# A change to a kernel

A Trainium2 kernel in raw Bass. Each change is traced through the code before it is run; then its result is given, and at the end why.

## The inputs

From the reference program:

~~~python
kernel_name = 'mk_gnn_resnorm_d1_gnn_r8_fbd0d4'
_drawn_inputs = setup_inputs
def setup_inputs(seed: int=0):
    np.random.seed(seed)
    _w = jnp.asarray
    def _rec_inputs():
        import jax
        import jax.numpy as jnp
        _gk = jax.random.key(seed)
        x = -0.0002117 + 1 * jax.random.normal(jax.random.fold_in(_gk, 1), (1250, 1024), jnp.float32)
        src = jax.random.randint(jax.random.fold_in(_gk, 2), (40000,), 0, 1250, jnp.int32)
        dst = jnp.minimum((1250 * jax.random.uniform(jax.random.fold_in(_gk, 3), (40000,)) ** 2.0).astype(jnp.int32), 9999)
        _o = jnp.argsort(dst, stable=True)
        src = src[_o]
        dst = dst[_o]
        return (x, src, dst)
    x, src, dst = _rec_inputs()
    def _L0_gnn_setup():
        import jax, jax.numpy as jnp
        import numpy as np
        N_NODES = 3125
        N_EDGES = 50000
        D = 1024
        def _sage_layer(h, edge_src, edge_dst, deg_inv, W_self, W_neigh, b):
            msg = h[edge_src]
            agg = jax.ops.segment_sum(msg, edge_dst, num_segments=h.shape[0])
            mean = agg * deg_inv[:, None]
            return h @ W_self + mean @ W_neigh + b
        key = jax.random.key(seed)
        ks = jax.random.split(key, 8)
        s = 1.0 / np.sqrt(D)
        return {'x': jax.random.normal(ks[0], (N_NODES, D), dtype=jnp.float32), 'edge_src': jax.random.randint(ks[1], (N_EDGES,), 0, N_NODES, dtype=jnp.int32), 'edge_dst': jax.random.randint(ks[2], (N_EDGES,), 0, N_NODES, dtype=jnp.int32), 'W_self0': jax.random.normal(ks[3], (D, D), dtype=jnp.float32) * s, 'W_neigh0': jax.random.normal(ks[4], (D, D), dtype=jnp.float32) * s, 'b0': jnp.zeros((D,), dtype=jnp.float32), 'W_self1': jax.random.normal(ks[5], (D, D), dtype=jnp.float32) * s, 'W_neigh1': jax.random.normal(ks[6], (D, D), dtype=jnp.float32) * s, 'b1': jnp.zeros((D,), dtype=jnp.float32)}
    _L0_gnn_all = _L0_gnn_setup()
    _L0_gnn_in = {k: v for k, v in _L0_gnn_all.items() if k in ('W_self0', 'W_neigh0', 'b0', 'W_self1', 'W_neigh1', 'b1')}
    del _L0_gnn_all
    return {'x': x, 'src': src, 'dst': dst, 'L0_gnn_W_self0': _L0_gnn_in['W_self0'], 'L0_gnn_W_neigh0': _L0_gnn_in['W_neigh0'], 'L0_gnn_b0': _L0_gnn_in['b0'], 'L0_gnn_W_self1': _L0_gnn_in['W_self1'], 'L0_gnn_W_neigh1': _L0_gnn_in['W_neigh1'], 'L0_gnn_b1': _L0_gnn_in['b1']}
def setup_inputs(seed=0):
    import zlib
    import numpy as np
    out = dict(_drawn_inputs(seed))
    spreads = {'L0_gnn_b0': (0.0, 0.1), 'L0_gnn_b1': (0.0, 0.1)}
    factors = {}
    for name, (base, spread) in spreads.items():
        noise = np.random.default_rng([zlib.crc32(name.encode()), seed]).standard_normal(out[name].shape)
        drawn = base * np.exp(spread * noise) if base else spread * noise
        out[name] = jnp.asarray(drawn.astype(out[name].dtype))
    for name, factor in factors.items():
        out[name] = (out[name] * factor).astype(out[name].dtype)
    return out
~~~

## The kernel

This version passes the check below. Parts that the changes do not touch are left out, as marked.

~~~python
from contextlib import ExitStack
import concourse.bass as bass
from concourse import mybir
ALU = mybir.AluOpType
ACT = mybir.ActivationFunctionType
AX = mybir.AxisListType
F32 = mybir.dt.float32
F16 = mybir.dt.float16
I32 = mybir.dt.int32
U16 = mybir.dt.uint16
RMAX = bass.bass_isa.ReduceOp.max
P = 128
WIN = 24
CK = 2
GR = 2
RING = 4
HOT = 8
ZK = 2 * P
def gnn_kernel(nc, x, src, dst, Wn0, Ws0, b0, Wn1, Ws1, b1, out):
    N, D = x.shape
    E = src.shape[0]
    TP = 125
    JT = N // TP
    KT = D // P
    HD = D // 2
    GE = CK * TP
    NG = E // GE
    NWIN = -(-N // WIN)
    NPAD = NWIN * WIN
    HN = JT * WIN
    assert N == TP * JT and D == P * KT and E == GE * NG and HD <= 512 and HN <= 512
    CH = [420, 420, N - 840]
    CO = [0, 420, 840]
    DEG = (6, 7, 2)
    SELF = (4, 5, 3)
    BLK = JT * P
    RE = GR * GE
    NR = NG // GR
    GT = NG // JT
    EARLY = HOT
    LATE = NG - EARLY - (JT - 1) * GT
    GK = GT // KT
    IT = JT // 2
    SAME = 7
    assert GT == GK * KT and GT % HOT == 0 and LATE % HOT == 0 and 0 < LATE <= GT and NR * RE == E and SAME * GE <= 2048 - 2 * (GE - 1) + GE
    with ExitStack() as ctx:
        def sb(name, shape, dt):
            return ctx.enter_context(nc.sbuf_tensor(name, shape, dt))
        def sem(name):
            return ctx.enter_context(nc.semaphore(name))
# ... lines 51 to 53 left out
        ws = sb("ws", [P, KT + 1, 2, D], F16)
        A = sb("A", [P, JT, NPAD], U16)
# ... lines 56 to 70 left out
        S = sb("S", [P, 64], F32)
        nwin_i = sb("nwin_i", [1, 2], I32)
        SG = sb("SG", [P, 2, GR], F32)
# ... lines 74 to 77 left out
        ps = ctx.enter_context(nc.psum_tensor("ps", [P, 8, 512], F32))
# ... lines 79 to 84 left out
        AF = A[:].bitcast(F16)
        A32 = A[:].bitcast(I32)
        QH = HOT * CK * HN
# ... lines 88 to 104 left out
        def raw(w, k, n=1):
            return w[:, k + 1:k + 1 + n].rearrange("p k h d -> p k (h d)").bitcast(F32)
        def bank(b, n=2):
            return ps[:, b:b + n, :].rearrange("p b c -> p (b c)")
        col = {}
        def c(name, rows=P):
            i = col.setdefault(name, len(col))
            assert i < 64, name
            return S[0:rows, i:i + 1]
        edges_in = sem("edges_in")
        x_in = [sem(f"x_in{j}") for j in range(JT)]
        wn0_in = [sem(f"wn0_in{k}") for k in range(KT // 2)]
        w_in = {n: sem(f"{n}_in") for n in ("ws0", "wn1", "ws1")}
        b0_in = sem("b0_in")
        b1_in = sem("b1_in")
        consts_ready = sem("consts_ready")
        A_zeroed = sem("A_zeroed")
        dve_step = sem("dve_step")
        pool_step = sem("pool_step")
        edges_float = sem("edges_float")
        edges_turned = sem("edges_turned")
        edges_diag = sem("edges_diag")
        edges_spread = sem("edges_spread")
        table_ready = sem("table_ready")
# ... lines 129 to 133 left out
        sums_done = sem("sums_done")
# ... lines 135 to 138 left out
        scale_ready = sem("scale_ready")
# ... lines 140 to 142 left out
        w_high = sem("w_high")
        w_low = sem("w_low")
# ... lines 145 to 170 left out
        WN = {"wn0": (wn, ws, Wn0), "ws0": (ws, ws, Ws0), "wn1": (wn, wn, Wn1), "ws1": (ws, ws, Ws1)}
        ORDER = ["x", "wn0", "b0", "ws0", "wn1", "h", "ws1"]
        SPLIT = ["wn0", "ws0", "wn1", "ws1"]
        MC = {"x": 0} | {n: JT + KT * m for m, n in enumerate(SPLIT)}
        def load_weights(eng, name):
            _, buf, dram = WN[name]
            d = dram.rearrange("(k p) d -> p k d", p=P)
            for k in range(0, KT, 2):
                landed = wn0_in[k // 2] if name == "wn0" else w_in[name]
                eng.dma_start(raw(buf, k, 2), d[:, k:k + 2, :]).then_inc(landed, 16)
        def apart(eng):
            eng.sem_inc(passed, 1)
        @block.sync
        def _(sp):
            sp.dma_start(eraw[:, 0, :], dst.rearrange("(g e) -> g e", e=RE)).then_inc(edges_in, 16)
            sp.dma_start(eraw[:, 1, :], src.rearrange("(g e) -> g e", e=RE)).then_inc(edges_in, 16)
            for j in range(JT):
                sp.dma_start(xraw[0:TP, j, :], x[j * TP:(j + 1) * TP, :]).then_inc(x_in[j], 16)
            load_weights(sp, "wn0")
            sp.dma_start(b0c[:], b0.rearrange("(f p) -> p f", p=P), allow_slow_non_contiguous=True).then_inc(b0_in, 16)
            sp.wait_ge(w_low, KT)
            load_weights(sp, "ws0")
            sp.wait_ge(panel_ready, 2 * JT)
# ... lines 194 to 196 left out
            sp.wait_ge(panel_ready, 3 * JT)
            sp.dma_start(b1bc, b1.rearrange("(a d) -> a d", a=1).to_broadcast([TP, D])).then_inc(b1_in, 16)
            def rows(i):
                for r in range(2):
                    t = 2 * i + r
                    if not isinstance(i, int) or i >= 1:
                        sp.wait_ge(y_part, t - 1)
                    sp.dma_start(xres[r], x[bass.ds(t * TP, TP), :]).then_inc(x_again[r], 16)
# ... lines 205 to 208 left out
        def _(pool):
            own = [0]
            def link(ins):
                own[0] += 1
                ins.then_inc(pool_step, 1)
                pool.wait_ge(pool_step, own[0])
            link(pool.memset(ones[:], 1.0))
            link(pool.memset(ones16[:], 1.0))
# ... lines 217 to 221 left out
            pool.iota(iota_q[:], [[1, HN]], base=0, channel_multiplier=0,
                      allow_small_or_imprecise_dtypes=True).then_inc(consts_ready, 1)
            pool.memset(A32, 0).then_inc(A_zeroed, 1)
            pool.wait_ge(table_ready, 1)
            nwin = pool.value_load(nwin_i[0:1, 0:1], min_val=1, max_val=NWIN)
            def add(s, r, first, base):
                if not first:
                    pool.wait_ge(counts_added, s)
                pool.wait_ge(counts_copied, s + 1)
                apart(pool)
                a = A32[0:TP, :, bass.ds(base, WIN // 2)]
                pool.tensor_tensor(a, a, stage32[0:TP, r], ALU.add).then_inc(counts_added, 1)
            def ring(i):
                _, bases = nc.values_load_multi_w_load_instructions(
                    base_i[0:1, bass.ds(RING * i, RING)], engines=[pool.engine], min_val=0,
                    max_val=(NPAD - WIN) // 2, skip_runtime_bounds_check_because="clamped where it is computed")
                for r in range(RING):
                    add(RING * i + r, r, isinstance(i, int) and i == 0 and r == 0, bases[r])
            def spread(n):
                pool.wait_ge(maxes_ready, n + 1)
                pool.partition_all_reduce(c("all" + ORDER[n]), c("max" + ORDER[n]), P, RMAX).then_inc(max_spread, 1)
            spread(0)
            pool.wait_ge(A_zeroed, 1)
            for i in range(EARLY // RING):
                ring(i)
            spread(1)
            spread(2)
            with pool.Fori(EARLY // RING, (EARLY + 4 * GT) // RING) as i:
                ring(i)
            spread(3)
            with pool.Fori((EARLY + 4 * GT) // RING, NG // RING) as i:
                ring(i)
            with pool.If(nwin > 1):
                with pool.Fori(1, nwin) as w:
                    with pool.Fori(0, NG // RING) as i:
                        for r in range(RING):
                            add(w * NG + RING * i + r, r, False, w * (WIN // 2))
            for n in range(4, 7):
                spread(n)
            pool.wait_ge(b1_in, 16)
            def residual(i):
                for r in range(2):
                    pool.wait_ge(x_again[r], 16 * (i + 1))
                    pool.tensor_tensor(xres[r], xres[r], b1bc, ALU.add).then_inc(xb_ready, 1)
            with pool.Fori(0, IT) as i:
                residual(i)
        @block.tensor
        def _(pe):
# ... lines 270 to 277 left out
            pe.matmul(ps[:, 5, 0:2 * NG], ones[0:NR, :], eb.rearrange("p a g h -> p (a g h)"), start=True,
                      stop=True).then_inc(edges_spread, 1)
            def count(s, r, slot, banks):
                pe.wait_ge(onehots_made, s + 1)
                if not (isinstance(s, int) and s < banks):
                    pe.wait_ge(counts_copied, s - banks + 1)
                for k in range(CK):
                    ins = pe.matmul(ps[0:TP, 8 - banks + r, 0:HN], lohot[0:TP, slot, k, 0:TP],
                                    qhot[0:TP, slot, k, :],
                                    start=(k == 0), stop=(k == CK - 1))
                ins.then_inc(counts_ready, 1)
            for s in range(EARLY):
                count(s, s % 2, s % HOT, 2)
            for j in range(JT):
                pe.wait_ge(x_in[j], 16)
                if j == 2:
                    pe.wait_ge(table_ready, 1)
                if j >= 3:
                    pe.wait_ge(panel_out, j - 2)
                for k in range(KT):
                    b, o = divmod(k * P, 512)
                    ins = pe.transpose(ps[:, 2 * (j % 3) + b, o:o + TP], xraw[0:TP, j, k * P:(k + 1) * P],
                                       ident[0:TP, 0:TP])
                ins.then_inc(panel_ready, 1)
            def panel(i, r, lhs, w, layer):
                t = 2 * i + r
                pe.wait_ge(panel_out, (1 + layer) * JT + t - 1)
                if layer == 1 and isinstance(t, int) and t == 1:
                    pe.wait_ge(pre_ready, 3 * KT)
                for k in range(KT):
                    if layer == 0:
                        for g in range(k * GK, (k + 1) * GK):
                            if not (isinstance(t, int) and t == JT - 1 and g >= LATE):
                                count(EARLY + t * GT + g, g % RING, g % HOT, RING)
                        if isinstance(i, int) and t == 0:
                            pe.wait_ge(w_low, k + 1)
                    elif isinstance(i, int) and t == 0:
                        pe.wait_ge(h_low, 3 * (k + 1))
                    for a, bs in ((0, (0, 1)), (1, (0,))):
                        for b in bs:
                            for half in range(2):
                                ins = pe.matmul(ps[0:TP, 2 * r + half, :], lhs(a, k, t),
                                                w[:, k, b, half * HD:(half + 1) * HD],
                                                start=(k == 0 and a == 0 and b == 0),
                                                stop=(k == KT - 1 and a == 1))
                ins.then_inc(panel_ready, 1)
            def node_tiles(lhs, w, layer):
                for r in range(2):
                    panel(0, r, lhs, w, layer)
                with pe.Fori(1, IT - 1 + layer) as i:
                    for r in range(2):
                        panel(i, r, lhs, w, layer)
                if layer == 0:
                    for r in range(2):
                        panel(IT - 1, r, lhs, w, layer)
# ... lines 333 to 336 left out
            with pe.If(nwin > 1):
                with pe.Fori(1, nwin) as w:
                    with pe.Fori(0, NG // HOT) as i:
                        for r in range(HOT):
                            count(w * NG + HOT * i + r, r % RING, r, RING)
            def self_part(f, n):
                if not isinstance(f, int):
                    pe.wait_ge(pre_ready, 3 * f + n - 2)
                for k in range(KT):
                    for a, b in ((0, 0), (0, 1), (1, 0)):
                        pe.matmul(ps[:, SELF[n], 0:CH[n]], ws[:, k, a, bass.ds(f * P, P)],
                                  xT[b][:, k, CO[n]:CO[n] + CH[n]],
                                  start=(k == 0 and a == 0 and b == 0), stop=(k == KT - 1 and a == 1))
            def neighbour_part(f, n):
                for j in range(JT):
                    for a in range(2):
                        ins = pe.matmul(ps[:, n, 0:CH[n]], zflat[0:TP, bass.ds((2 * f + 2 + a) * BLK + j * P, P)],
                                        AF[0:TP, j, CO[n]:CO[n] + CH[n]],
                                        start=(j == 0 and a == 0), stop=(j == JT - 1 and a == 1))
                ins.then_inc(unit_ready, 1)
            pe.wait_ge(w_low, 2 * KT)
            pe.wait_ge(counts_copied, nwin * NG)
            for n in range(3):
                if n == 2:
                    pe.wait_ge(panel_out, 2 * JT)
                self_part(0, n)
            pe.wait_ge(A_ready, 1)
# ... lines 364 to 378 left out
            with pe.Fori(1, KT) as f:
                for n in range(3):
                    self_part(f, n)
                    neighbour_part(f, n)
            pe.wait_ge(w_low, 3 * KT)
            pe.wait_ge(pre_ready, 3 * KT - 1)
            node_tiles(lambda a, k, t: zh[:, k, a, bass.ds(t * TP, TP)], wn, 1)
            pe.wait_ge(w_low, 4 * KT)
            def tile(i, r, first):
                t = 2 * i + r
                g = 4 * (1 - r)
# ... lines 390 to 415 left out
        def _(act):
            def take(s, r, banks):
                act.wait_ge(counts_ready, s + 1)
                if not (isinstance(s, int) and s < RING):
                    act.wait_ge(counts_added, s - RING + 1)
                act.activation(stage[0:TP, r], ps[0:TP, 8 - banks + r % banks, 0:HN].rearrange("p (j w) -> p j w", j=JT),
                               ACT.Copy).then_inc(counts_copied, 1)
            act.wait_ge(consts_ready, 2)
            for j in range(JT):
                act.wait_ge(x_in[j], 16)
                act.activation(unread[0:TP], xraw[0:TP, j, :], ACT.Abs,
                               accum_out=mx[0:TP, j:j + 1]).then_inc(sums_done, 1)
                act.wait_ge(sums_done, j + 1)
            for s in range(EARLY):
                take(s, s % RING, 2)
            act.wait_ge(scale_ready, 1)
            for j in range(JT):
                act.wait_ge(panel_ready, j + 1)
                act.activation(xT[0][:, :, j * TP:(j + 1) * TP],
                               bank(2 * (j % 3)).rearrange("p (k n) -> p k n", n=P)[:, :, 0:TP],
                               ACT.Copy, scale=c("s_x")).then_inc(high_ready, 1)
                if j in (2, 4, 6, 7):
                    n = (2, 4, 6, 7).index(j)
                    act.wait_ge(wn0_in[n], 16)
                    act.activation(wn[:, KT, 0, :], raw(ws, 2 * n + 1).rearrange("p k d -> p (k d)"), ACT.Abs,
                                   accum_out=mx[:, MC["wn0"] + 2 * n + 1:MC["wn0"] + 2 * n + 2]).then_inc(sums_done, 1)
                    act.wait_ge(sums_done, JT + n + 1)
            def split(name, k):
                n = SPLIT.index(name)
                if name != "wn0":
                    act.wait_ge(w_low, n * KT + k)
                w, wr, _ = WN[name]
                act.activation(w[:, bass.ds(k, 1), 0, :].rearrange("p k d -> p (k d)"),
                               wr[:, bass.ds(k + 1, 1)].rearrange("p k h d -> p (k h d)").bitcast(F32),
                               ACT.Copy, scale=c("s_" + name)).then_inc(w_high, 1)
            def z0out(a, t):
                return zh[0:TP, 1:KT + 1, a, bass.ds(t * P, P)]
            def row_sums(k):
                act.wait_ge(w_in["ws0"], 16 * KT // 2)
                act.activation(wn[:, KT, 0, :], raw(ws, k).rearrange("p k d -> p (k d)"), ACT.Abs,
                               accum_out=mx[:, MC["ws0"] + k:MC["ws0"] + k + 1]).then_inc(sums_done, 1)
                act.wait_ge(sums_done, JT + KT // 2 + k + 1)
            def panels(i, layer, splits=None, sums=False):
                for r in range(2):
                    t = 2 * i + r
                    for g in range(GT):
                        if layer == 0 and isinstance(t, int) and t == 0 and g % GK == 0:
                            for k in range(0 if g == 0 else g // GK + 1, min(g // GK + 2, KT)):
                                split("wn0", k)
                        if layer == 0 and not (isinstance(t, int) and t == JT - 1 and g >= LATE):
                            take(EARLY + t * GT + g, g % RING, RING)
                        if splits == "ws0":
                            if isinstance(t, int) and t == JT - 1:
                                if g in (3, 5, 7):
                                    split(splits, KT - 3 + g // 2 - 1)
                            elif g == 7:
                                split(splits, t - 4)
                        elif splits and g in (3, 9):
                            split(splits, 4 * i - 8 + 2 * r + g // 6)
                        if sums and g % 4 == 3:
                            row_sums(4 * r + g // 4)
                    act.wait_ge(panel_ready, (1 + layer) * JT + t + 1)
                    p = bank(2 * r)[0:TP]
                    if layer == 0:
                        act.activation(z0out(0, t), p.rearrange("p (f c) -> p f c", f=KT), ACT.Copy,
                                       scale=2.0 ** -13).then_inc(high_ready, 1)
                    else:
                        act.activation(z1[0][:, bass.ds(t, 1), :].rearrange("p j d -> p (j d)"), p, ACT.Copy,
                                       scale=c("s_z1", TP)).then_inc(high_ready, 1)
            act.wait_ge(scale_ready, 2)
            panels(0, 0)
            panels(1, 0, sums=True)
            act.wait_ge(scale_ready, 3)
            with act.Fori(2, 4) as i:
                panels(i, 0, "ws0")
# ... lines 491 to 499 left out
            def unit(f, n):
                v = 3 * f + n
                act.wait_ge(pre_ready, v + 1)
                apart(act)
                act.activation(h32[:, n, 0:CH[n]], pre[:, n, 0:CH[n]], ACT.Relu,
                               bias=b0h[:, bass.ds(f, 1)]).then_inc(h32_ready, 1)
                act.wait_ge(h32_ready, v + 1)
                act.activation(zflat[:, bass.ds(2 * f * BLK + CO[n], CH[n])], h32[:, n, 0:CH[n]],
                               ACT.Copy).then_inc(h_high, 1)
            with act.Fori(0, 3) as f:
                for n in range(3):
                    unit(f, n)
            act.wait_ge(scale_ready, 4)
            with act.Fori(3, KT - 1) as f:
                for n in range(3):
# ... lines 515 to 517 left out
            for n in range(3):
                unit(KT - 1, n)
            act.wait_ge(scale_ready, 5)
            with act.Fori(0, 2) as i:
                panels(i, 1)
            act.wait_ge(scale_ready, 6)
            with act.Fori(2, 4) as i:
                panels(i, 1, "ws1")
            panels(4, 1)
            def finish(i, r, first):
                t = 2 * i + r
                act.wait_ge(var_ready, t + 1)
                act.activation(ln[0:TP, r, 1:2], ln[0:TP, r, 0:1], ACT.Sqrt).then_inc(std_ready, 1)
                act.wait_ge(shift_ready, t + 1)
                if not first:
                    act.wait_ge(o_stored[r], 16 * i)
                act.activation(obuf[r], ybuf[r], ACT.Identity, bias=ln[0:TP, r, 3:4],
                               scale=ln[0:TP, r, 2:3]).then_inc(o_ready, 1)
                act.wait_ge(o_ready, t + 1)
                act.dma_start(out[bass.ds(t * TP, TP), :], obuf[r]).then_inc(o_stored[r], 16)
# ... lines 538 to 545 left out
        def _(dve):
            own = [0]
            def link(ins):
                own[0] += 1
                ins.then_inc(dve_step, 1)
                dve.wait_ge(dve_step, own[0])
# ... lines 552 to 570 left out
            R = 1.5 * 2.0 ** 23
# ... lines 572 to 592 left out
            link(dve.tensor_scalar(base, base, fl[:, 6:7], None, ALU.mult))
            dve.tensor_scalar(base_i[:], basebc[0:1], 0.5, None, ALU.mult).then_inc(table_ready, 1)
            def find_q(step):
                bb = basebc[0:TP].rearrange("p (g h c) -> p h c g", h=GR, c=1).to_broadcast([TP, GR, CK, NR])
                qv = q[0:TP]
                step(dve.tensor_tensor(qv.rearrange("p (h c) g -> p h c g", h=GR),
                                       dv.rearrange("p (h c) g -> p h c g", h=GR), bb, ALU.subtract))
                step(dve.tensor_scalar(tmp, qv, 0.0, None, ALU.is_ge))
                step(dve.scalar_tensor_tensor(tmp, qv, float(WIN), tmp, ALU.is_lt, ALU.mult))
                step(dve.tensor_tensor(qv, qv, hiv, ALU.add))
                step(dve.tensor_tensor(qv, qv, tmp, ALU.mult))
                step(dve.tensor_scalar(qv, qv, -1.0, None, ALU.add))
            tmp = inside[0:TP]
            find_q(link)
            def onehots(s, r, row):
                if not (isinstance(s, int) and s < HOT):
                    dve.wait_ge(counts_ready, s - HOT + 1)
                for k in range(CK):
                    b = (r % GR) * CK + k
                    dve.tensor_scalar(lohot[0:TP, r, k, :], iota_lo[0:TP, :], lo[0:TP, b, bass.ds(row, 1)],
                                      None, ALU.is_equal)
                    ins = dve.tensor_scalar(qhot[0:TP, r, k, :], iota_q[0:TP, :], q[0:TP, b, bass.ds(row, 1)],
                                            None, ALU.is_equal)
                ins.then_inc(onehots_made, 1)
            def pow2(name, source):
                link(dve.tensor_scalar(c("t_" + name), source, 2.0 ** -40, None, ALU.max))
                link(dve.tensor_scalar(c("p_" + name).bitcast(I32), c("t_" + name).bitcast(I32), 0x7F800000, None,
                                       ALU.bitwise_and))
                link(dve.reciprocal(c("r_" + name), c("p_" + name)))
            def scale(name):
                n = ORDER.index(name)
                dve.wait_ge(max_spread, n + 1)
                pow2(name, c("all" + name))
                ins = dve.tensor_scalar(c("s_" + name), c("r_" + name), 8192.0, None, ALU.mult)
                own[0] += 1
                ins.then_inc(dve_step, 1)
                dve.wait_ge(dve_step, own[0])
            def signal(s):
                dve.sem_inc(s, 1)
            def tensor_max(name, n, cols):
                dve.tensor_reduce(c("max" + name), mx[:, cols:cols + n], AX.X, ALU.max).then_inc(maxes_ready, 1)
            def wmax(name, k):
                dve.wait_ge(w_in[name], 16 * KT // 2)
                dve.tensor_reduce(mx[:, bass.ds(MC[name] + k // 2, 1)],
                                  WN[name][1][:, bass.ds(k + 1, 2)].rearrange("p k h d -> p (k h d)").bitcast(F32),
                                  AX.X, ALU.max, apply_absolute_value=True).then_inc(max_done, 1)
            def lsplit(name, k):
                n = SPLIT.index(name)
                dve.wait_ge(w_high, n * KT + k + 1)
                w, wr, _ = WN[name]
                dve.scalar_tensor_tensor(w[:, bass.ds(k, 1), 1, :].rearrange("p k d -> p (k d)"),
                                         wr[:, bass.ds(k + 1, 1)].rearrange("p k h d -> p (k h d)").bitcast(F32),
                                         c("s_" + name),
                                         w[:, bass.ds(k, 1), 0, :].rearrange("p k d -> p (k d)"),
                                         ALU.mult, ALU.subtract).then_inc(w_low, 1)
            def xlow(j):
                dve.wait_ge(high_ready, j + 1)
                dve.scalar_tensor_tensor(xT[1][:, :, j * TP:(j + 1) * TP],
                                         bank(2 * (j % 3)).rearrange("p (k n) -> p k n", n=P)[:, :, 0:TP],
                                         c("s_x"), xT[0][:, :, j * TP:(j + 1) * TP],
                                         ALU.mult, ALU.subtract).then_inc(panel_out, 1)
            def ahead(s0, n):
                for s in range(s0, s0 + n):
                    onehots(s, s % HOT, s // GR)
            def max_wn0(n):
                dve.wait_ge(wn0_in[n], 16)
                dve.tensor_reduce(mx[:, MC["wn0"] + 2 * n:MC["wn0"] + 2 * n + 1],
                                  raw(ws, 2 * n).rearrange("p k d -> p (k d)"),
                                  AX.X, ALU.max, apply_absolute_value=True).then_inc(max_done, 1)
            ahead(0, EARLY)
            dve.wait_ge(sums_done, JT)
            tensor_max("x", JT, 0)
            ahead(EARLY, 2)
            scale("x")
            signal(scale_ready)
            for j in range(JT):
                xlow(j)
                for n in {1: (0,), 3: (1,), 5: (2, 3)}.get(j, ()):
                    max_wn0(n)
                if j == 6:
                    dve.wait_ge(max_done, KT // 2)
                    dve.wait_ge(sums_done, JT + KT // 2)
                    tensor_max("wn0", KT, MC["wn0"])
                    dve.wait_ge(b0_in, 16)
                    dve.tensor_reduce(c("maxb0"), b0c[:], AX.X, ALU.max,
                                      apply_absolute_value=True).then_inc(maxes_ready, 1)
            ahead(EARLY + 2, HOT - 2)
            scale("wn0")
            signal(scale_ready)
            def low(t, r, layer):
                dve.wait_ge(high_ready, (1 + layer) * JT + t + 1)
                p = bank(2 * r)[0:TP]
                if layer == 0:
                    dve.scalar_tensor_tensor(zh[0:TP, 1:KT + 1, 1, bass.ds(t * P, P)],
                                             p.rearrange("p (f c) -> p f c", f=KT), 2.0 ** -13,
                                             zh[0:TP, 1:KT + 1, 0, bass.ds(t * P, P)],
                                             ALU.mult, ALU.subtract).then_inc(panel_out, 1)
                else:
                    dve.scalar_tensor_tensor(z1[1][:, bass.ds(t, 1), :].rearrange("p j d -> p (j d)"), p,
                                             c("s_z1", TP), z1[0][:, bass.ds(t, 1), :].rearrange("p j d -> p (j d)"),
                                             ALU.mult, ALU.subtract).then_inc(panel_out, 1)
            def nothing(i, m):
                pass
            def z_tile(i, r, extra=nothing):
                t = 2 * i + r
                first = isinstance(t, int) and t == 0
                for g in range(GT):
                    if first and g % GK == 0:
                        lsplit("wn0", g // GK)
                    if not (first and g % GK or isinstance(t, int) and t == JT - 1 and g >= LATE):
                        n = HOT + g // GK if first else g
                        onehots(EARLY + t * GT + n, n % HOT, EARLY // GR + t * (GT // GR) + n // GR)
                    if g == 6 and not first:
                        low(t - 1, 1 - r, 0)
                    if g % 2:
                        extra(t, g)
            for t in range(4):
                z_tile(t // 2, t % 2)
            dve.wait_ge(sums_done, JT + KT // 2 + KT)
            tensor_max("ws0", KT, MC["ws0"])
            scale("ws0")
            signal(scale_ready)
            def split_ws0(t, g):
                if isinstance(t, int) and t == JT - 1:
                    if g >= GT - 6:
                        lsplit("ws0", KT - 3 + (g - GT + 6) // 2)
                elif g == 11:
                    lsplit("ws0", t - 4)
            with dve.Fori(2, 4) as i:
                for r in range(2):
                    z_tile(i, r, split_ws0)
            for r in range(2):
                z_tile(JT // 2 - 1, r, split_ws0)
            def groups(i, extra):
                for r in range(2):
                    if not (isinstance(i, int) and i == 0 and r == 0):
                        low(2 * i + r - 1, 1 - r, 1)
                    for m in range(2):
                        extra(i, 2 * r + m)
            nwin = dve.value_load(nwin_i[0:1, 0:1], min_val=1, max_val=NWIN)
            with dve.If(nwin > 1):
                with dve.Fori(1, nwin) as w:
                    dve.wait_ge(onehots_made, w * NG)
                    n_step = [0]
                    def step(ins):
                        n_step[0] += 1
                        ins.then_inc(win_step, 1)
                        dve.wait_ge(win_step, (w - 1) * 7 + n_step[0])
# ... lines 741 to 746 left out
            def mul(o, a, b, f=1.0):
                link(dve.scalar_tensor_tensor(c(o), c(a), f, c(b), ALU.mult, ALU.mult))
            link(dve.tensor_tensor(c("pw"), c("p_wn0"), c("p_ws0"), ALU.add))
            mul("bound", "p_x", "pw", 4.0)
            dve.wait_ge(max_spread, ORDER.index("b0") + 1)
            link(dve.tensor_tensor(c("bound"), c("bound"), c("allb0"), ALU.add))
            pow2("h", c("bound"))
# ... lines 754 to 759 left out
            low(JT - 1, 1, 0)
            dve.wait_ge(counts_added, nwin * NG)
            dve.tensor_copy(AF[0:TP], A[0:TP]).then_inc(A_ready, 1)
            dve.wait_ge(deg_ready, 1)
            link(dve.tensor_scalar(dinvT[0:TP], ps[0:TP, 6, 0:JT], 1.0, None, ALU.max))
            link(dve.reciprocal(dinvT[0:TP], dinvT[0:TP]))
            dve.tensor_tensor(dp, dinvT[0:TP].rearrange("p (j a) -> p j a", a=1).to_broadcast([TP, JT, TP]),
                              ident[0:TP, 0:TP].rearrange("p (a n) -> p a n", a=1).to_broadcast([TP, JT, TP]),
                              ALU.mult).then_inc(dinv_diag, 1)
            for n in range(3):
                m = min(4, JT - 4 * n) * TP
# ... lines 771 to 774 left out
            def hlow(f, n):
                dve.wait_ge(h_high, 3 * f + n + 1)
                dve.tensor_tensor(zflat[:, bass.ds((2 * f + 1) * BLK + CO[n], CH[n])], h32[:, n, 0:CH[n]],
                                  zflat[:, bass.ds(2 * f * BLK + CO[n], CH[n])], ALU.subtract).then_inc(h_low, 1)
                dve.tensor_reduce(hmx[:, bass.ds(3 * f + n, 1)], h32[:, n, 0:CH[n]], AX.X,
                                  ALU.max).then_inc(hmax_done, 1)
            def unit(f, n):
                v = 3 * f + n
                dve.wait_ge(unit_ready, v + 1)
                dve.tensor_tensor(pre[:, n, 0:CH[n]], ps[:, n, 0:CH[n]], dinvbc[:, CO[n]:CO[n] + CH[n]],
                                  ALU.mult).then_inc(dsum, 1)
                dve.wait_ge(dsum, v + 1)
                dve.scalar_tensor_tensor(pre[:, n, 0:CH[n]], ps[:, SELF[n], 0:CH[n]], c("cs"), pre[:, n, 0:CH[n]],
                                         ALU.mult, ALU.add).then_inc(pre_ready, 1)
            def units(f):
                for n in range(3):
                    unit(f, n)
                    if n:
                        hlow(f, n - 1)
                    elif not (isinstance(f, int) and f == 0):
                        hlow(f - 1, 2)
# ... lines 796 to 800 left out
            dve.wait_ge(max_done, 2 * (KT // 2))
            tensor_max("wn1", KT // 2, MC["wn1"])
            scale("wn1")
            signal(scale_ready)
            with dve.Fori(3, KT - 1) as f:
                units(f)
                for k in range(2):
                    lsplit("wn1", 2 * f - 6 + k)
            units(KT - 1)
            hlow(KT - 1, 2)
            dve.wait_ge(hmax_done, 3 * KT)
            dve.tensor_reduce(c("maxh"), hmx[:], AX.X, ALU.max).then_inc(maxes_ready, 1)
            dve.wait_ge(max_spread, ORDER.index("h") + 1)
            pow2("hs", c("allh"))
            link(dve.tensor_scalar(c("s_z1"), c("r_hs"), 2.0 ** -10, None, ALU.mult))
# ... lines 816 to 820 left out
            groups(1, lambda i, m: wmax("ws1", 2 * m))
            dve.wait_ge(max_done, 3 * (KT // 2))
            tensor_max("ws1", KT // 2, MC["ws1"])
            scale("ws1")
            signal(scale_ready)
            mul("cs1", "p_h", "p_ws1", 2.0 ** -27)
            with dve.Fori(2, 4) as i:
                groups(i, lambda i, m: lsplit("ws1", 4 * i - 8 + m))
            groups(4, nothing)
            low(JT - 1, 1, 1)
            def finish(i, r, first):
                t = 2 * i + r
                g = 4 * (1 - r)
                y = ybuf[r]
                dve.wait_ge(xb_ready, t + 1)
                dve.wait_ge(out_ready, t + 1)
                if not first:
                    dve.wait_ge(o_ready, t - 1)
                dve.scalar_tensor_tensor(y, bank(g + 2)[0:TP], dinvT[0:TP, bass.ds(t, 1)], xres[r],
                                         ALU.mult, ALU.add).then_inc(y_part, 1)
                dve.wait_ge(y_part, t + 1)
                dve.scalar_tensor_tensor(y, bank(g)[0:TP], c("cs1", TP), y, ALU.mult, ALU.add).then_inc(y_ready, 1)
                dve.wait_ge(y_ready, t + 1)
                for h in range(2):
                    ins = dve.bn_stats(st[0:TP, r, 6 * h:6 * h + 6], y[:, h * HD:(h + 1) * HD])
                ins.then_inc(stat_ready, 1)
                dve.wait_ge(stat_ready, t + 1)
                apart(dve)
                dve.bn_aggr(mv[0:TP, r, :], st[0:TP, r, :]).then_inc(aggr_ready, 1)
                dve.wait_ge(aggr_ready, t + 1)
                dve.tensor_scalar(ln[0:TP, r, 0:1], mv[0:TP, r, 1:2], 1e-5, None, ALU.add).then_inc(var_ready, 1)
                dve.wait_ge(std_ready, t + 1)
                dve.reciprocal(ln[0:TP, r, 2:3], ln[0:TP, r, 1:2]).then_inc(rstd_ready, 1)
                dve.wait_ge(rstd_ready, t + 1)
                dve.scalar_tensor_tensor(ln[0:TP, r, 3:4], mv[0:TP, r, 0:1], -1.0, ln[0:TP, r, 2:3],
                                         ALU.mult, ALU.mult).then_inc(shift_ready, 1)
            finish(0, 0, True)
            finish(0, 1, True)
# ... lines 859 to 861 left out
_INS = ["x", "src", "dst", "L0_gnn_W_neigh0", "L0_gnn_W_self0", "L0_gnn_b0", "L0_gnn_W_neigh1", "L0_gnn_W_self1",
        "L0_gnn_b1"]
def kernel(**inputs):
# ... lines 865 to 870 left out
    for name in _INS:
        a = _np.ascontiguousarray(inputs[name])
        arrays[f"in_{name}"] = a
        args.append(nc.dram_tensor(f"in_{name}", a.shape, _mybir.dt.from_np(a.dtype), kind="ExternalInput").ap())
    args.append(nc.dram_tensor("out_0", inputs["x"].shape, _mybir.dt.float32, kind="ExternalOutput").ap())
# ... lines 876 to 879 left out
~~~

## The check

Each version is built for the chip and then run in the instruction-level simulator with its race detector on. The run must end, and the outputs must be finite and agree with the reference within bounds. A version can fail by a data race, a semaphore race, a deadlock, NaN or inf, wrong values, a read of memory that it has not written, or a refusal by the build. The simulator fills memory that was never written with NaN and refuses most reads of bytes that still belong to an earlier tile.

## Change 1, to the kernel above

~~~diff
--- before.py
+++ after.py
@@ -178,6 +178,15 @@
             for k in range(0, KT, 2):
                 landed = wn0_in[k // 2] if name == "wn0" else w_in[name]
                 eng.dma_start(raw(buf, k, 2), d[:, k:k + 2, :]).then_inc(landed, 16)
+        def lsplit(eng, name, k):
+            n = SPLIT.index(name)
+            eng.wait_ge(w_high, n * KT + k + 1)
+            w, wr, _ = WN[name]
+            eng.scalar_tensor_tensor(w[:, bass.ds(k, 1), 1, :].rearrange("p k d -> p (k d)"),
+                                     wr[:, bass.ds(k + 1, 1)].rearrange("p k h d -> p (k h d)").bitcast(F32),
+                                     c("s_" + name),
+                                     w[:, bass.ds(k, 1), 0, :].rearrange("p k d -> p (k d)"),
+                                     ALU.mult, ALU.subtract).then_inc(w_low, 1)
         def apart(eng):
             eng.sem_inc(passed, 1)
         @block.sync
@@ -246,11 +255,20 @@
                 ring(i)
             spread(1)
             spread(2)
-            with pool.Fori(EARLY // RING, (EARLY + 4 * GT) // RING) as i:
+            with pool.Fori(EARLY // RING, (EARLY + 3 * GT + GT // 2) // RING) as i:
                 ring(i)
             spread(3)
-            with pool.Fori((EARLY + 4 * GT) // RING, NG // RING) as i:
+            for i in range((EARLY + 3 * GT + GT // 2) // RING, (EARLY + 4 * GT) // RING):
                 ring(i)
+            pool.wait_ge(scale_ready, 3)
+            with pool.Fori(4, JT - 1) as t:
+                for m in range(GT // RING):
+                    ring(EARLY // RING + t * (GT // RING) + m)
+                lsplit(pool, "ws0", t - 4)
+            for m in range(LATE // RING):
+                ring(EARLY // RING + (JT - 1) * (GT // RING) + m)
+            for k in range(JT - 5, KT):
+                lsplit(pool, "ws0", k)
             with pool.If(nwin > 1):
                 with pool.Fori(1, nwin) as w:
                     with pool.Fori(0, NG // RING) as i:
@@ -286,7 +304,7 @@
                                     qhot[0:TP, slot, k, :],
                                     start=(k == 0), stop=(k == CK - 1))
                 ins.then_inc(counts_ready, 1)
-            for s in range(EARLY):
+            for s in range(EARLY - 2):
                 count(s, s % 2, s % HOT, 2)
             for j in range(JT):
                 pe.wait_ge(x_in[j], 16)
@@ -299,6 +317,9 @@
                     ins = pe.transpose(ps[:, 2 * (j % 3) + b, o:o + TP], xraw[0:TP, j, k * P:(k + 1) * P],
                                        ident[0:TP, 0:TP])
                 ins.then_inc(panel_ready, 1)
+                if j in (1, 2):
+                    s = EARLY - 3 + j
+                    count(s, s % 2, s % HOT, 2)
             def panel(i, r, lhs, w, layer):
                 t = 2 * i + r
                 pe.wait_ge(panel_out, (1 + layer) * JT + t - 1)
@@ -426,7 +447,7 @@
                 act.activation(unread[0:TP], xraw[0:TP, j, :], ACT.Abs,
                                accum_out=mx[0:TP, j:j + 1]).then_inc(sums_done, 1)
                 act.wait_ge(sums_done, j + 1)
-            for s in range(EARLY):
+            for s in range(4):
                 take(s, s % RING, 2)
             act.wait_ge(scale_ready, 1)
             for j in range(JT):
@@ -434,8 +455,10 @@
                 act.activation(xT[0][:, :, j * TP:(j + 1) * TP],
                                bank(2 * (j % 3)).rearrange("p (k n) -> p k n", n=P)[:, :, 0:TP],
                                ACT.Copy, scale=c("s_x")).then_inc(high_ready, 1)
-                if j in (2, 4, 6, 7):
-                    n = (2, 4, 6, 7).index(j)
+                for s in {0: (4, 5), 1: (6,), 2: (7,)}.get(j, ()):
+                    take(s, s % RING, 2)
+                if j in (1, 3, 5, 6):
+                    n = (1, 3, 5, 6).index(j)
                     act.wait_ge(wn0_in[n], 16)
                     act.activation(wn[:, KT, 0, :], raw(ws, 2 * n + 1).rearrange("p k d -> p (k d)"), ACT.Abs,
                                    accum_out=mx[:, MC["wn0"] + 2 * n + 1:MC["wn0"] + 2 * n + 2]).then_inc(sums_done, 1)
@@ -472,8 +495,8 @@
                                 split(splits, t - 4)
                         elif splits and g in (3, 9):
                             split(splits, 4 * i - 8 + 2 * r + g // 6)
-                        if sums and g % 4 == 3:
-                            row_sums(4 * r + g // 4)
+                        if sums and g % 2 and g < (6 if r else 10):
+                            row_sums(5 * r + g // 2)
                     act.wait_ge(panel_ready, (1 + layer) * JT + t + 1)
                     p = bank(2 * r)[0:TP]
                     if layer == 0:
@@ -636,15 +659,6 @@
                 dve.tensor_reduce(mx[:, bass.ds(MC[name] + k // 2, 1)],
                                   WN[name][1][:, bass.ds(k + 1, 2)].rearrange("p k h d -> p (k h d)").bitcast(F32),
                                   AX.X, ALU.max, apply_absolute_value=True).then_inc(max_done, 1)
-            def lsplit(name, k):
-                n = SPLIT.index(name)
-                dve.wait_ge(w_high, n * KT + k + 1)
-                w, wr, _ = WN[name]
-                dve.scalar_tensor_tensor(w[:, bass.ds(k, 1), 1, :].rearrange("p k d -> p (k d)"),
-                                         wr[:, bass.ds(k + 1, 1)].rearrange("p k h d -> p (k h d)").bitcast(F32),
-                                         c("s_" + name),
-                                         w[:, bass.ds(k, 1), 0, :].rearrange("p k d -> p (k d)"),
-                                         ALU.mult, ALU.subtract).then_inc(w_low, 1)
             def xlow(j):
                 dve.wait_ge(high_ready, j + 1)
                 dve.scalar_tensor_tensor(xT[1][:, :, j * TP:(j + 1) * TP],
@@ -665,10 +679,11 @@
             ahead(EARLY, 2)
             scale("x")
             signal(scale_ready)
+            max_wn0(0)
             for j in range(JT):
                 xlow(j)
-                for n in {1: (0,), 3: (1,), 5: (2, 3)}.get(j, ()):
-                    max_wn0(n)
+                if j in (0, 2, 4):
+                    max_wn0(j // 2 + 1)
                 if j == 6:
                     dve.wait_ge(max_done, KT // 2)
                     dve.wait_ge(sums_done, JT + KT // 2)
@@ -676,9 +691,10 @@
                     dve.wait_ge(b0_in, 16)
                     dve.tensor_reduce(c("maxb0"), b0c[:], AX.X, ALU.max,
                                       apply_absolute_value=True).then_inc(maxes_ready, 1)
-            ahead(EARLY + 2, HOT - 2)
-            scale("wn0")
-            signal(scale_ready)
+                if j == 7:
+                    scale("wn0")
+                    signal(scale_ready)
+            ahead(EARLY + 2, 2)
             def low(t, r, layer):
                 dve.wait_ge(high_ready, (1 + layer) * JT + t + 1)
                 p = bank(2 * r)[0:TP]
@@ -693,36 +709,33 @@
                                              ALU.mult, ALU.subtract).then_inc(panel_out, 1)
             def nothing(i, m):
                 pass
-            def z_tile(i, r, extra=nothing):
+            def z_tile(i, r, extra=None):
                 t = 2 * i + r
                 first = isinstance(t, int) and t == 0
                 for g in range(GT):
                     if first and g % GK == 0:
-                        lsplit("wn0", g // GK)
-                    if not (first and g % GK or isinstance(t, int) and t == JT - 1 and g >= LATE):
-                        n = HOT + g // GK if first else g
+                        lsplit(dve, "wn0", g // GK)
+                    if not (first and g % 4 == 3 or isinstance(t, int) and t == JT - 1 and g >= LATE):
+                        n = 4 + g - (g + 1) // 4 if first else g
                         onehots(EARLY + t * GT + n, n % HOT, EARLY // GR + t * (GT // GR) + n // GR)
                     if g == 6 and not first:
                         low(t - 1, 1 - r, 0)
-                    if g % 2:
-                        extra(t, g)
+                    if extra:
+                        extra(g)
+            def max_ws0(g):
+                if g == GT - 5:
+                    dve.wait_ge(sums_done, JT + KT // 2 + KT)
+                    tensor_max("ws0", KT, MC["ws0"])
+                if g == GT - 1:
+                    scale("ws0")
+                    signal(scale_ready)
             for t in range(4):
-                z_tile(t // 2, t % 2)
-            dve.wait_ge(sums_done, JT + KT // 2 + KT)
-            tensor_max("ws0", KT, MC["ws0"])
-            scale("ws0")
-            signal(scale_ready)
-            def split_ws0(t, g):
-                if isinstance(t, int) and t == JT - 1:
-                    if g >= GT - 6:
-                        lsplit("ws0", KT - 3 + (g - GT + 6) // 2)
-                elif g == 11:
-                    lsplit("ws0", t - 4)
-            with dve.Fori(2, 4) as i:
+                z_tile(t // 2, t % 2, max_ws0 if t == 3 else None)
+            with dve.Fori(2, JT // 2 - 1) as i:
                 for r in range(2):
-                    z_tile(i, r, split_ws0)
+                    z_tile(i, r)
             for r in range(2):
-                z_tile(JT // 2 - 1, r, split_ws0)
+                z_tile(JT // 2 - 1, r)
             def groups(i, extra):
                 for r in range(2):
                     if not (isinstance(i, int) and i == 0 and r == 0):
@@ -805,7 +818,7 @@
             with dve.Fori(3, KT - 1) as f:
                 units(f)
                 for k in range(2):
-                    lsplit("wn1", 2 * f - 6 + k)
+                    lsplit(dve, "wn1", 2 * f - 6 + k)
             units(KT - 1)
             hlow(KT - 1, 2)
             dve.wait_ge(hmax_done, 3 * KT)
@@ -825,7 +838,7 @@
             signal(scale_ready)
             mul("cs1", "p_h", "p_ws1", 2.0 ** -27)
             with dve.Fori(2, 4) as i:
-                groups(i, lambda i, m: lsplit("ws1", 4 * i - 8 + m))
+                groups(i, lambda i, m: lsplit(dve, "ws1", 4 * i - 8 + m))
             groups(4, nothing)
             low(JT - 1, 1, 1)
             def finish(i, r, first):
~~~

### Trace

1. Hunks in diff order.
   - `lsplit` becomes shared with an `eng` argument: reads `w_high`, `s_<name>`, raw fp32 and the high half; writes the low half; increments `w_low`.
   - Pool: rings regrouped, `spread(3)` moved earlier, a wait on `scale_ready` 3, and the eight `ws0` low splits issued between rings and, for k = 5, 6, 7, after the last one.
   - PE: six early counts, then two after the transposes of j = 1 and 2 (banks 6, 7).
   - ACT: four early takes, the rest after j = 0, 1, 2; wn0 sums at j = 1, 3, 5, 6; `row_sums` spacing changed.
   - DVE: own `lsplit` removed, `max_wn0` earlier, `scale("wn0")` at j = 7, `ahead` shortened, new one-hot schedule in tile 0, `ws0` max and scale inside tile 3, `split_ws0` gone, call sites renamed.

2. Constants: N = 1250, E = 40000, so JT = 10, KT = 8, GE = 250, NG = 160, GT = 16, EARLY = 8, LATE = 160 - 8 - 144 = 8, GK = 2, RING = 4, HOT = 8.

3. Ring coverage on Pool. Early rings are 0 and 1. `Fori(2, 16)` gives rings 2 to 15, the static loop 16 and 17. For t = 4 the indices are 2 + 16 + m = 18 to 21, for t = 8 they are 34 to 37, and the tail is 38 and 39. All 40 rings appear once, in order.

4. Early counts. Do the moved counts 6 and 7 stall PE? Count 6 follows the j = 1 transposes and waits `counts_copied` 5, which is take 4, issued by ACT after j = 0. Count 7 follows j = 2 and waits 6, take 5, also after j = 0. ACT takes 6 after j = 1 and 7 after j = 2. Transposes use banks 0 to 5 and these counts 6 and 7, so the banks stay apart. Before them, takes 0 to 3 need counts 0 to 3, which PE issues first. No cycle here.

5. One-hots in tile 0: n = 4 + g - (g + 1)//4, skipping g % 4 == 3. g = 0, 1, 2 give 4, 5, 6; g = 4, 5, 6 give 7, 8, 9; g = 8, 9, 10 give 10, 11, 12; g = 12, 13, 14 give 13, 14, 15. With `ahead(8, 2)` and `ahead(10, 2)` supplying n = 0 to 3, all sixteen are made once, in order. Step s waits for `counts_ready` s - 7, so the eight slots are respected.

6. wn0 scale at j = 7. The tensor max at j = 6 waits `sums_done` 14; ACT's fourth sum follows its j = 6 copy, which precedes DVE's `xlow(6)` need. Pool reaches `spread(1)` after adds 0 to 7, and takes 4 to 7 finish by j = 2. The four `max_wn0` calls run before the max. This closes.

7. ws0 maximum. `row_sums` indices: r = 0, g = 1, 3, 5, 7, 9 give 0 to 4; r = 1, g = 1, 3, 5 give 5 to 7. The last is after take 8 + 48 + 5 = 61. DVE waits for `sums_done` 22 at g = 11, having made one-hots through 67. Take 61 needs `counts_added` 58; Pool adds through 63 before `spread(3)`. So the maximum and its spread can complete, and `scale("ws0")` at g = 15 follows. The scale's `dve_step` wait precedes `signal(scale_ready)`, and Pool waits for 3 before it reads `s_ws0`.

8. Pool operands of `scalar_tensor_tensor` are all SBUF: `ws` fp32 view, `ws` fp16, `S` column. The Trainium skill's PSUM page bars GpSimd from PSUM only; nothing here is in PSUM. It does not say whether this opcode is accepted on GpSimd, so a refusal stays a small open risk.

9. Could two engines' increments of `w_low` mix? ACT's first `ws0` split waits `w_low` 8, its `w_high` increment gates Pool's first, and the wn1 splits wait for 16 or more. DVE's wn0, Pool's ws0 and DVE's wn1 increments are chained.

10. Does Pool's wait on ACT agree with ACT's wait on Pool, in the middle trips? ACT runs `split("ws0", t - 4)` at g = 7 and first waits `act.wait_ge(w_low, n * KT + k)` with n = 1. At t = 4, split 0 comes after take 79 and waits 8. Pool adds 72 to 87, then `lsplit` 0 waits `w_high` 9. At t = 5, ACT reaches take 95, which needs `counts_added` 92, adds through 91; Pool does those after `lsplit` 0. ACT's split 1 then waits `w_low` 9, already given. t = 8 is alike: Pool finishes adds 136 to 151, then `lsplit` 4, bringing `w_low` to 13.

11. The last tile, t = 9. The ACT call for tiles 8 and 9 lies in left-out lines 491 to 499; the printed `t == JT - 1` branch, unaltered by the diff, is what it must reach to cover the last three splits. There, `if g in (3, 5, 7): split(splits, KT - 3 + g // 2 - 1)` gives k = 5, 6, 7, each after that g's `take`.
   - g = 3: take 155, then split 5 waits `w_low` 13, which is `lsplit` 4. It passes.
   - g = 4, 5: takes 156 and 157 need `counts_added` 153 and 154, which Pool gives from adds through 153. After g = 5 `counts_copied` reaches 158.
   - Still g = 5: split 6 waits `w_low` 8 + 6 = 14, which is `lsplit` 5.

12. Where is `lsplit` 5? Pool runs `for m in range(LATE // RING): ring(...)`, rings 38 and 39, and only then `for k in range(JT - 5, KT)`, k = 5, 6, 7. Ring 39 adds s = 156 to 159. Adds 156 and 157 go through; add 158 does `pool.wait_ge(counts_copied, 159)`. That increment is take 158, at ACT's g = 6, behind split 6 in ACT's program. ACT waits for Pool's `lsplit` 5, and Pool waits for ACT's take 158.

13. Could anything else raise either semaphore? `counts_copied` is incremented only in `take`, by ACT. `w_low` is incremented only in `lsplit`, and the DVE has no `ws0` call left; its wn1 splits need `w_high` beyond 16, from ACT itself. Earlier, DVE made the low split 5 at g = 11 without needing any take of the last ring, so the same ACT order was harmless. Here the cycle has no exit, on any timing.

14. Forecast: the data and bank orderings examined close, and the operand question of step 8 is only possible. The cycle between ACT's split 6 and Pool's add 158 is met on every schedule, so the run is expected to stop in layer 0's last tile.

Verdict before the run: it deadlocks (chance of passing: 4 in 100).

### Result

The version was refused by the build.

~~~text
ValueError: I-623: Engine Pool is invalid for TensorScalarPtr instruction. Must be DVE. A scalar_tensor_tensor runs only on the Vector engine (DVE), and the compiler refuses the program. Use nc.vector.scalar_tensor_tensor
  line 889, in kernel: gnn_kernel(nc, *args)
  line 217, in gnn_kernel: @block.gpsimd
  line 267, in _: lsplit(pool, "ws0", t - 4)
  line 185, in lsplit: eng.scalar_tensor_tensor(w[:, bass.ds(k, 1), 1, :].rearrange("p k d -> p (k d)"),
~~~

## Trying a fix

The build refuses `eng.scalar_tensor_tensor` when `lsplit(pool, "ws0", t - 4)` issues it: Pool is invalid for TensorScalarPtr, and only the DVE runs this opcode. Step 8 left that open. The new Pool calls set it off, and the tail's `lsplit(pool, "ws0", k)` repeats the slip. The repair keeps the eight `ws0` splits on Pool with an opcode it already runs: `tensor_tensor`, first scaling the raw fp32 row in place by a broadcast `s_ws0`, then subtracting the high half. ACT has read that row before `w_high` rises, but the subtraction needs a wait on the product. The cycle of steps 11 to 13 lies behind the refusal, so split 5 must move between the two last rings, 38 and 39.

~~~diff
--- before.py
+++ after.py
@@ -250,4 +250,14 @@
                 pool.wait_ge(maxes_ready, n + 1)
                 pool.partition_all_reduce(c("all" + ORDER[n]), c("max" + ORDER[n]), P, RMAX).then_inc(max_spread, 1)
+            def lower(k):
+                pool.wait_ge(w_high, KT + k + 1)
+                apart(pool)
+                scaled = ws[:, bass.ds(k + 1, 1)].rearrange("p k h d -> p (k h d)").bitcast(F32)
+                pool.tensor_tensor(scaled, scaled, c("s_ws0").to_broadcast([P, D]), ALU.mult).then_inc(pool_step, 1)
+                pool.wait_ge(pool_step, own[0] + k + 1)
+                apart(pool)
+                pool.tensor_tensor(ws[:, bass.ds(k, 1), 1, :].rearrange("p k d -> p (k d)"), scaled,
+                                   ws[:, bass.ds(k, 1), 0, :].rearrange("p k d -> p (k d)"),
+                                   ALU.subtract).then_inc(w_low, 1)
             spread(0)
             pool.wait_ge(A_zeroed, 1)
@@ -265,9 +275,11 @@
                 for m in range(GT // RING):
                     ring(EARLY // RING + t * (GT // RING) + m)
-                lsplit(pool, "ws0", t - 4)
+                lower(t - 4)
             for m in range(LATE // RING):
                 ring(EARLY // RING + (JT - 1) * (GT // RING) + m)
-            for k in range(JT - 5, KT):
-                lsplit(pool, "ws0", k)
+                if m == 0:
+                    lower(JT - 5)
+            for k in range(JT - 4, KT):
+                lower(k)
             with pool.If(nwin > 1):
                 with pool.Fori(1, nwin) as w:
~~~

Both Pool operations are now `tensor_tensor`, and `s_ws0` is a power of two, so the product in place is exact. After ring 38, `counts_added` is 156, enough for takes 156 to 159; split 5 lifts `w_low` to 14 and frees ACT's split 6, so ring 39 can finish. Risks are the mixed fp32 and fp16 operands, Pool's registers in the four-ring loop body, and the left-out ACT call for the last tiles. A pass is more likely than not. Chance of passing: 72 in 100.

The patched version passed the check.

The run confirms that Pool may run both `tensor_tensor` instructions and that the last tile ends; the patched version was not run on a chip. The patch cures the refusal, at the price of one more compute instruction, one more wait and two `apart` increments per split. The cycle, resting on a left-out ACT call, and the `apart` calls were not tested alone. "must move between the two last rings" is too strong: after ring 37 `counts_added` is 152, enough for take 155, so split 5 could also precede ring 38.

## Why change 1 failed

The rule that a `scalar_tensor_tensor` runs only on the DVE comes from the message alone, and is decided when the kernel is built, before any semaphore or value matters. In the passing kernel the printed lines issue this opcode only through `dve`, which is what protected them; the calls `lsplit(dve, "wn0", ...)` and its fellows remain legal. For the order behind it: Pool's low split may not stand behind an add whose take ACT issues only after waiting for that same low split.

On a chip. The build refuses this version, so no program exists and nothing reaches a chip.

The trace in hindsight. Step 8 went wrong. It checked the memories of the operands, wrote "nothing here is in PSUM", and left the opcode as "a small open risk". Moving an instruction to another engine needs the opcode itself checked. The printed code gave a warning, though no proof: every printed `scalar_tensor_tensor` of the passing kernel is issued by `dve`, while Pool computes with `tensor_tensor`, `memset`, `iota` and `partition_all_reduce`. Step 14 then ranked a run-time cycle above a refusal, although a build check comes first.

The cycle of steps 11 to 13 recounts correctly from the printed branch. It rests on the left-out call for tiles 8 and 9, so it is likely, but no run met it: the build refused the version that had it. The patched version does not have it, since `lower(JT - 5)` follows ring 38, whose last add is 155.

To carry over. When a change moves an instruction to another engine, check first whether that engine may issue that opcode at all, as well as whether it can reach the operands' memory; `scalar_tensor_tensor` is accepted on DVE only.
